# A change to a kernel

A Trainium2 kernel in raw Bass. Each change is traced through the code before it is run; then its result is given, and at the end why.

## The inputs

From the reference program:

~~~python
kernel_name = 'mk_flamingo_gated_d1_seqx_r8_361fb1'
~~~

The reference program's inputs, by name, type and shape:

~~~text
x: float32 [8, 128, 512]
ctx_4096: float32 [8, 128, 512]
mask_BxSxS2_bk0: bool [8, 128, 128]
g_xattn: float32 [1]
g_ffn: float32 [1]
L0_xattn_position_bias: float32 [32, 128, 128]
L0_xattn_ln_weight: float32 [512]
L0_xattn_w_q: float32 [4096, 512]
L0_xattn_w_k: float32 [4096, 512]
L0_xattn_w_v: float32 [4096, 512]
L0_xattn_w_out: float32 [512, 4096]
L0_ffn_W_base: float32 [512, 512]
L0_ffn_b_base: float32 [512]
L0_ffn_W_router: float32 [8, 512]
L0_ffn_A: float32 [8, 16, 512]
L0_ffn_B: float32 [8, 512, 16]
~~~

## The kernel

This version passes the check below. Parts that the changes do not touch are left out, as marked.

~~~python
from contextlib import ExitStack
import concourse.bass as bass
from concourse import mybir
F32 = mybir.dt.float32
F32R = mybir.dt.float32r
BF16 = mybir.dt.bfloat16
U8 = mybir.dt.uint8
U32 = mybir.dt.uint32
ALU = mybir.AluOpType
ACT = mybir.ActivationFunctionType
AX = mybir.AxisListType
P = 128
B = 8
D = 512
DC = D // P
H = 32
HALF = B // 2
W = HALF * P
PAIRS = H // 2
STEPS = 4 * PAIRS
E = 8
R = 16
ER = E * R
LW = ER + E
EPS = 1e-5
SCALING = 32 / R
MASKED = 1e30
WARM_UP = 30
M1, M2, M3, M4, M5, M6, M7 = range(7)
VORD = (M1, M2, M5, M6, M7, M3, M4)
UORD = (M1, M2, M6, M5, M7, M3, M4)
NP = 7
GROUPS = 4
HT = ((0, 0), (1, 1), (0, 1), (1, 0))
STEP_OF = {ht: j for j, ht in enumerate(HT)}
SLOT_PRODUCTS = ((2, 2), (1, 2), (2, 2), (1, 2))
WRING = 4
VRING = 5
ORING = 4
EARLY = 5
EARLY_PAIRS = 3
LAST_PAIRS = 4
ROUTE_SHIFTED = 3
ROUTE_STEPS = 19
X_SPLITS = {(2, 1): (0,), (2, 2): (1,), (2, 3): (2,), (2, 4): (3,), (2, 5): (4,), (2, 6): (5,), (3, 0): (6,)}
def flamingo_block(nc, x, ctx_t, mask, gates, bias, ln_w, w_qk, w_v, w_o, w_base, w_lora, w_up, b_base, out):
    v_dram = nc.dram_tensor("v_spill", (PAIRS, 2, 2, P, HALF, P), F32, kind="Internal").ap()
    at_dram = nc.dram_tensor("at_spill", (PAIRS, P, 2, 2, W), F32, kind="Internal").ap()
    stack = ExitStack()
    with stack:
        def sb(name, shape, dt=F32, on=stack):
            return on.enter_context(nc.sbuf_tensor(name, shape, dt))
        def sem(name):
            return stack.enter_context(nc.semaphore(name))
        mask8 = sb("mask8", [P, B, P], U8)
        mneg = sb("mneg", [P, B, P], BF16)
        ident = sb("ident", [P, P])
        allowed = sb("allowed", [P, B])
        lnw = sb("lnw", [P, DC])
        gate = sb("gate", [P, 2])
        tg = sb("tg", [P, 2])
        half_pow = sb("half_pow", [P, 2, HALF])
        stats = sb("stats", [P, B, 6])
        mv = sb("mv", [P, B, 2])
        scales = sb("scales", [P, 2, B])
        shift = sb("shift", [P, B])
        gated = sb("gated", [P, 2, B])
        nmax = sb("nmax", [P, HALF])
        sums = sb("sums", [P, HALF])
        rinv = sb("rinv", [P, HALF])
        expert = sb("expert", [P, E])
        first = ExitStack()
        with first:
            sb("x_pad0", [P, 9 * 2048], on=first)
            xs1 = sb("xs1", [P, HALF, D], on=first)
            sb("x_pad2", [P, 2048], on=first)
            x_raw = [sb("x_raw0", [P, HALF, D], on=first)]
            sb("x_pad1", [P, 2048], on=first)
            x_raw.append(sb("x_raw1", [P, HALF, D], on=first))
            tok = sb("tok", [P, 2 * DC * W], on=first)
            xs = sb("xs", [P, HALF, D], on=first)
            raw_v = sb("raw_v", [P, 2, 2, 2, W], on=first)
            wv = sb("wv", [P, 2, 2, 2, W], F32R, on=first)
            sv = sb("sv", [P, 2, 2, W], on=first)
            v_tmp = sb("v_tmp", [P, 2, HALF, W], on=first)
            stage = sb("stage", [P, HALF, HALF, P], on=first)
        second = ExitStack()
        cb, xb = {}, {}
# ... lines 89 to 106 left out
        with third:
# ... lines 108 to 113 left out
            sb("o_pad", [P, 1024], on=third)
            acc = sb("acc", [P, B, D], on=third)
            raw_base = sb("raw_base", [P, DC, D], on=third)
            base_hi = sb("base_hi", [P, DC, D], F32R, on=third)
# ... lines 118 to 121 left out
            raw_up = sb("raw_up", [P, D], on=third)
            up_hi = sb("up_hi", [P, D], F32R, on=third)
            up_lo = sb("up_lo", [P, D], F32R, on=third)
            bb = sb("bb", [P, D], on=third)
            xn = sb("xn", [P, 2, D], on=third)
            x1_hi = sb("x1_hi", [P, HALF, DC, P], F32R, on=third)
            x1_lo = sb("x1_lo", [P, HALF, DC, P], F32R, on=third)
            hw = sb("hw", [P, 2, P], on=third)
            hwt = sb("hwt", [P, 2, 2, P], F32R, on=third)
            lg = sb("lg", [P, 2, E], on=third)
            lmax = sb("lmax", [P, 2], on=third)
# ... lines 133 to 140 left out
        bank = [stack.enter_context(nc.psum_tensor(f"bank{n}", [P, W], F32)) for n in range(8)]
# ... lines 142 to 145 left out
        ps_o = [bank[6], bank[7], bank[0], bank[4], bank[5], bank[1], bank[2], bank[3]]
        ps_x1 = [ps_o[0], ps_o[1], ps_o[3], ps_o[4], ps_o[0], ps_o[1], ps_o[6], ps_o[7]]
        ps_lora = [ps_o[2], ps_o[5], ps_o[2], ps_o[5]]
        b11_in, a11_in, early_hi_ok, early_lo_ok = sem("b11_in"), sem("a11_in"), sem("early_hi_ok"), sem("early_lo_ok")
# ... lines 150 to 171 left out
        acc_ok, x1_ok, bn1_ok, mv1_ok, rstd1_ok, x1n_ok, x1b_ok = [
            sem(n) for n in ("acc_ok", "x1_ok", "bn1_ok", "mv1_ok", "rstd1_ok", "x1n_ok", "x1b_ok")]
# ... lines 174 to 176 left out
        hwt_ps, hwt_hi_ok, hwt_lo_ok, y_ps, y_ok = [sem(n) for n in ("hwt_ps", "hwt_hi_ok", "hwt_lo_ok", "y_ps", "y_ok")]
        stored = sem("stored")
# ... lines 179 to 181 left out
        def ctx_q(c, n):
            return ctx_raw[:, n, 2 * c:2 * c + 2, :]
        def x_q(c, n):
            return x_f[:, 2 * c:2 * c + 2, W * n:W * n + W]
        def token_source(quarter, m):
            return {M1: quarter(0, 0), M2: quarter(1, 0), M3: quarter(1, 1), M4: tt[1], M5: tt[0], M6: tt[1], M7: tt[0]}[m]
        def x_of(t):
            return x_raw[t // HALF][:, t % HALF, :]
        def by_chunk(weights):
            return weights.rearrange("p k (c n) -> p c k n", c=2)
        def by_pair(weights):
            return weights.rearrange("p c (k n) -> p c k n", k=2)
        def first_wv(c):
            return raw_v[:, 0, 0, :, 2 * P * c:2 * P * c + 2 * P]
        def first_split(n, c):
            return wv[:, 0, n, c, :].rearrange("p (k n) -> p k n", k=2)
        def raw_v_q(r, c):
            return raw_v[:, r, c, :, :]
        def wv_source(m):
            return {M1: raw_v_q(0, 0), M2: raw_v_q(0, 1), M3: sv[:, 1, :, :], M4: raw_v_q(1, 1),
                    M5: sv[:, 0, :, :], M6: sv[:, 1, :, :], M7: sv[:, 0, :, :]}[m]
        def raw_q(p, r, c):
            return raw[:, p % 2, r, :, c, :]
        def wq_source(p, m):
            return {M1: raw_q(p, 0, 0), M2: raw_q(p, 0, 1), M3: sq[:, 1, :, :], M4: raw_q(p, 1, 1),
                    M5: sq[:, 0, :, :], M6: sq[:, 1, :, :], M7: sq[:, 2, :, :]}[m]
        def cols(k):
            return slice(P * k, P * k + P)
        def v_evac(g, m, t):
            at = {M1: 0, M5: 1, M6: 2, M4: 3, M2: 0, M7: 1, M3: 2}[m]
            return (16 if m in (M1, M5, M6, M4) else 12) * g + 4 * at + t + 1
        def evac(p, m, w):
            at = {M1: 0, M6: 1, M5: 2, M4: 3, M2: 0, M7: 1, M3: 2}[m]
            return (8 if m in (M1, M5, M6, M4) else 6) * p + 2 * at + w + 1
        def unit_of(p, m):
            return NP * p + UORD.index(m)
        def three_passes(pe, dst, pairs, first=True, last=True):
            n, total = 0, 3 * len(pairs)
            for (l_hi, l_lo), (r_hi, r_lo) in pairs:
                for a, b in ((l_hi, r_hi), (l_hi, r_lo), (l_lo, r_hi)):
                    mm = pe.matmul(dst, a, b, start=first and n == 0, stop=last and n == total - 1, skip_group_check=True)
                    n += 1
            return mm
        STAGE_ORDER = (M2, M7, M3, M4)
        def stage_use(g, m):
            return 4 * g + STAGE_ORDER.index(m)
        def slot_products(s):
            if s < STEPS - 4:
                return SLOT_PRODUCTS[s % 4][0] + 1, SLOT_PRODUCTS[s % 4][1]
            return (1, 1) if s == STEPS - 4 else (0, 1)
        QUARTER = {M2: (0, 0), M7: (1, 1), M3: (0, 1), M4: (1, 0)}
        QSTEP = {m: STEP_OF[QUARTER[m]] for m in QUARTER}
        block = stack.enter_context(nc.Block())
        @block.sync
        def _(sp):
            def load_wv(g, r, c):
                own = w_v[4 * g + 2 * r:4 * g + 2 * r + 2, :, W * c:W * c + W]
                sp.dma_start(raw_v[:, r, c, :, :], own.rearrange("k p n -> p k n")).then_inc(wv_in[r][c], 16)
            def load_ctx(c, n):
                sp.dma_start(ctx_q(c, n), ctx_t[n, :, 2 * c:2 * c + 2, :]).then_inc(ctx_in[c, n], 16)
# ... lines 242 to 255 left out
            def store_v(g, m):
                r, n = QUARTER[m]
                for t in range(HALF):
                    if m == M4:
                        sp.wait_ge(va_ok, v_evac(g, m, t))
                    else:
                        sp.wait_ge(vd_ok, v_evac(g, m, t))
                    first_pair = 4 * g + 2 * r
                    dst = v_dram[first_pair:first_pair + 2, :, n, :, t, :].rearrange("q h p d -> p (q h) d")
                    sp.dma_start(dst, stage[:, t, :, :]).then_inc(v_stored[t], 16)
            def load_wq(p):
                for r in range(2):
                    sp.dma_start(raw[:, p % 2, r, :, :, :].rearrange("p w c n -> p (w c n)"),
                                 w_qk[2 * p + r, :, :]).then_inc(wq_in[p % 2][r], 16)
            def load_bias(p):
                sp.dma_start(bias_sb[:, p % 2, :, :], bias[p, :, :, :]).then_inc(bias_in[p % 2], 16)
            def load_v(s):
                h, n = HT[s % 4]
                sp.dma_start(v_sb[:, s % VRING, :, :], v_dram[s // 4, h, n, :, :, :]).then_inc(v_in[s % VRING], 16)
            for g in range(GROUPS):
                more = g + 1 < GROUPS
                store_v(g, M2)
                if more:
# ... lines 279 to 281 left out
                    load_wv(g + 1, 1, 0)
                else:
                    sp.wait_ge(xb_lo_ok, NP)
                    load_wq(0)
# ... lines 286 to 302 left out
            def load_o(q):
                for h in range(2):
                    if q:
                        sp.wait_ge(o_lo_ok, 4 * (q - 1) + 2 * h + 2)
                    sp.dma_start(raw_at[:, h, :], at_dram[q, :, h, :, :].rearrange("p t n -> p (t n)")).then_inc(o_in[h], 16)
                    sp.dma_start(raw_wo[:, h, :], w_o[q, :, D * h:D * h + D]).then_inc(o_in[h], 16)
            for p in range(PAIRS):
                if p + 2 < PAIRS:
                    sp.wait_ge(wq_lo_ok, NP * (p + 1))
                    load_wq(p + 2)
                for j in range(4):
                    s = 4 * p + j
                    h, n = HT[j]
                    sp.wait_ge(at_ok, s + 1)
                    sp.dma_start(at_dram[p, :, h, n, :], at_sb[:, s % 2, :]).then_inc(at_stored[s % 2], 16)
                    if s + VRING < STEPS:
                        sp.wait_ge(a_ps, s + 1)
                        load_v(s + VRING)
                    if j == 2 and p + 2 < PAIRS:
                        sp.wait_ge(bm_ok, 4 * p + 4)
                        load_bias(p + 2)
                    if (p, j) == (PAIRS - 2, 0):
                        sp.wait_ge(prod, 2 * (NP * (PAIRS - 1) + 1))
                        load_o(0)
                    if (p, j) == (PAIRS - 2, 1):
                        load_o(1)
                    if (p, j) == (PAIRS - 2, 3):
                        load_o(2)
                    if (p, j) == (PAIRS - 1, 1):
                        load_o(3)
            for n in range(2):
                sp.wait_ge(at_stored[n], 16 * STEPS // 2)
            load_o(4)
            sp.dma_start(acc[:, :, :], x).then_inc(x2_in, 16)
            load_o(5)
            sp.dma_start(raw_base[:, :, :].rearrange("p c n -> p (c n)"), w_base).then_inc(base_in, 16)
            load_o(6)
            sp.dma_start(raw_lora[:, :, :].rearrange("p c n -> p (c n)"), w_lora).then_inc(lora_in, 16)
            sp.dma_start(raw_up[:, :], w_up).then_inc(up_in, 16)
            sp.dma_start(bb[:, :], b_base).then_inc(bb_in, 16)
            for q in range(7, PAIRS):
                load_o(q)
            for t in range(B):
                sp.wait_ge(y_ok, t + 1)
                sp.dma_start(out[:, t, :], acc[:, t, :]).then_inc(stored, 16)
            sp.wait_ge(stored, 16 * B)
        @block.gpsimd
        def _(pool):
            pool.memset(ident[:, :], 0.0).then_inc(ident_zero, 1)
            pool.wait_ge(ident_zero, 1)
            pool.affine_select(out=ident[:, :], in_=ident[:, :], compare_op=ALU.not_equal, fill=1.0,
                               base=0, pattern=[[-1, P]], channel_multiplier=1).then_inc(ident_ok, 1)
            for e in range(E):
                pool.memset(expert[:, e:e + 1], float(e)).then_inc(consts_ok, 1)
            pool.memset(half_pow[:, :, :], -0.5).then_inc(consts_ok, 1)
            steps = [0]
            def link(op):
                op.then_inc(pool_chain, 1)
                steps[0] += 1
                pool.wait_ge(pool_chain, steps[0])
            def token_sum(n, quarter, ok, lo_ok):
                if n == 1:
                    pool.tensor_tensor(tt[0], quarter(0, 1), quarter(0, 0), ALU.subtract).then_inc(ok, 1)
                if n == 2:
                    pool.wait_ge(ok, 1)
                    pool.tensor_tensor(tt[1], quarter(1, 1), tt[0], ALU.subtract).then_inc(ok, 1)
                if n == 3:
                    pool.wait_ge(ok, 2)
                    pool.wait_ge(lo_ok, VORD.index(M5) + 1)
                    pool.tensor_tensor(tt[0], quarter(1, 1), quarter(0, 1), ALU.subtract).then_inc(ok, 1)
                if n == 4:
                    pool.wait_ge(lo_ok, VORD.index(M6) + 1)
                    pool.tensor_tensor(tt[1], quarter(1, 0), tt[1], ALU.subtract).then_inc(ok, 1)
            def rms_scales(h):
                own = slice(HALF * h, HALF * h + HALF)
                pool.wait_ge(mv_ok, HALF * h + HALF)
                mean, var = mv[:, own, 0], mv[:, own, 1]
                link(pool.tensor_scalar(scales[:, 0, own], var, EPS, 0.0, ALU.add, ALU.add))
                link(pool.tensor_scalar(scales[:, 1, own], scales[:, 0, own], EPS, 0.0, ALU.mult, ALU.add))
                link(pool.tensor_tensor(scales[:, 1, own], scales[:, 1, own], var, ALU.add))
                link(pool.tensor_tensor(scales[:, :, own], scales[:, :, own], half_pow[:, :, :], ALU.pow))
                link(pool.tensor_tensor(shift[:, own], mean, scales[:, 1, own], ALU.mult))
                pool.tensor_scalar(shift[:, own], shift[:, own], -1.0, 0.0, ALU.mult, ALU.add).then_inc(scales_ok, 1)
            pool.wait_ge(ctx_in[1, 1], 16)
            token_sum(2, ctx_q, ct_ok, cb_lo_ok)
# ... lines 388 to 393 left out
            pool.wait_ge(mask_in, 16)
            pool.tensor_scalar(mneg[:, :, :], mask8[:, :, :], -1.0, MASKED, ALU.add, ALU.mult).then_inc(mneg_ok, 1)
            pool.wait_ge(tanh_ok, 1)
            link(pool.tensor_scalar(gated[:, 0, :], scales[:, 0, :], tg[:, 0:1], -1.0, ALU.mult, ALU.mult))
            link(pool.tensor_tensor(gated[:, 1, :], mv[:, :, 0], gated[:, 0, :], ALU.mult))
            pool.tensor_scalar(gated[:, 0, :], gated[:, 0, :], -1.0, 1.0, ALU.mult, ALU.add).then_inc(gs_ok, 1)
            pool.wait_ge(xf_ok, 2 * DC)
            pool.wait_ge(xr_used, B)
# ... lines 402 to 405 left out
            def mask_step(s):
                p, j = s // 4, s % 4
                h, n = HT[j]
                if j == 0:
                    pool.wait_ge(bias_in[p % 2], 16 * (p // 2) + 16)
                if s:
                    pool.wait_ge(scored, s)
                else:
                    pool.wait_ge(mneg_ok, 1)
                head_bias = bias_sb[:, p % 2, h:h + 1, :].to_broadcast([P, HALF, P])
                pool.tensor_tensor(bm[:, :, :], head_bias, mneg[:, HALF * n:HALF * n + HALF, :], ALU.add).then_inc(bm_ok, 1)
            pool.wait_ge(wv_lo_ok, NP * GROUPS)
            mask_step(0)
# ... lines 419 to 424 left out
            def rstd1(g):
                own = slice(2 * g, 2 * g + 2)
                pool.wait_ge(mv1_ok, 2 * g + 2)
                link(pool.tensor_scalar(scales[:, 0, own], mv[:, own, 1], EPS, 0.0, ALU.add, ALU.add))
                pool.tensor_tensor(scales[:, 0, own], scales[:, 0, own], half_pow[:, 0, 0:2], ALU.pow).then_inc(rstd1_ok, 1)
            def add_bias(g):
                for t in (2 * g, 2 * g + 1):
                    pool.wait_ge(x1n_ok, t + 1)
                    pool.tensor_tensor(acc[:, t, :], acc[:, t, :], bb[:, :], ALU.add).then_inc(x1b_ok, 1)
            pool.wait_ge(bg_ok, 1)
            for g in range(4):
# ... lines 436 to 438 left out
        def _(act):
            def token_hi(i, quarter, into, sums_ok, hi_ok, loaded=None):
                m = VORD[i]
                if m in (M1, M2, M3):
                    if loaded:
                        act.wait_ge(loaded[{M1: (0, 0), M2: (1, 0), M3: (1, 1)}[m]], 16)
                else:
                    act.wait_ge(sums_ok, {M5: 1, M6: 2, M7: 3, M4: 4}[m])
                act.activation(into[m][:, 0, :, :], token_source(quarter, m), ACT.Copy).then_inc(hi_ok, 1)
            def wv_hi(v):
                g, i = divmod(v, NP)
                m = VORD[i]
                if m in (M1, M2, M4):
                    r, c = {M1: (0, 0), M2: (0, 1), M4: (1, 1)}[m]
                    act.wait_ge(wv_in[r][c], 16 * g + 16)
                else:
                    act.wait_ge(sv_ok, 4 * g + {M5: 1, M6: 2, M7: 3, M3: 4}[m])
                if v >= 2:
                    act.wait_ge(v_prod, HALF * (v - 1))
                act.activation(by_pair(wv[:, v % 2, 0, :, :]), by_chunk(wv_source(m)), ACT.Copy).then_inc(wv_hi_ok, 1)
# ... lines 459 to 478 left out
            def scale_tokens(h):
                act.wait_ge(scales_ok, h + 1)
                for n in range(HALF):
                    t = HALF * h + n
                    act.activation((xs, xs1)[h][:, n, :], x_raw[h][:, n, :], ACT.Identity, bias=shift[:, t:t + 1],
                                   scale=scales[:, 1, t:t + 1]).then_inc(xr_ok, 1)
            def transposed_tokens(h):
                act.wait_ge(xr_used, HALF * h + HALF)
                if h == 0:
                    act.wait_ge(ct_ok, 4)
                for c in range(DC):
                    act.activation(x_f[:, c, W * h:W * h + W], ps_vd[c][:, :], ACT.Copy, scale=lnw[:, c:c + 1]).then_inc(xf_ok, 1)
            def wq_hi(u):
                p, i = divmod(u, NP)
                m = UORD[i]
                if m in (M1, M2, M4):
                    act.wait_ge(wq_in[p % 2][1 if m == M4 else 0], 16 * (p // 2) + 16)
                else:
                    act.wait_ge(sq_ok, 4 * p + {M5: 1, M6: 2, M7: 3, M3: 4}[m])
# ... lines 498 to 510 left out
            for v in range(NP * GROUPS):
# ... lines 512 to 527 left out
                if (g, i) == (0, NP - 1):
                    act.wait_ge(small_in, 32)
                    act.activation(tg[:, :], gate[:, :], ACT.Tanh).then_inc(tanh_ok, 1)
                if (g, i) == (1, 2):
                    act.wait_ge(cb_lo_ok, NP)
# ... lines 533 to 560 left out
            def softmax_exp(s):
                act.wait_ge(nmax_ok, s + 1)
                for k in range(HALF):
                    last = act.activation(pr[:, s % 2, cols(k)], pr[:, s % 2, cols(k)], ACT.Exp, bias=nmax[:, k:k + 1],
                                          accum_out=sums[:, k:k + 1])
                last.then_inc(exp_ok, 1)
            def o_hi(q):
                for h in range(2):
# ... lines 569 to 573 left out
                    elif q < ORING:
                        act.wait_ge(prod, 2 * NP * PAIRS)
                    else:
                        act.wait_ge(o_pair, q - ORING + 1)
                    act.activation(at_hl[q % ORING][:, 0, h, :], raw_at[:, h, :], ACT.Copy).then_inc(o_hi_ok, 1)
# ... lines 579 to 581 left out
            def copy_attention(s):
                if s >= 0:
                    act.wait_ge(a_ps, s + 1)
                    if s >= 2:
                        act.wait_ge(at_stored[s % 2], 16 * (s // 2))
                    act.activation(at_sb[:, s % 2, :], ps_at[:, :], ACT.Copy).then_inc(at_ok, 1)
# ... lines 588 to 618 left out
            for q in range(ORING, PAIRS):
                o_hi(q)
                if q == 4:
                    act.wait_ge(x2_in, 16)
                    for t in range(B):
                        act.activation(acc[:, t, :], acc[:, t, :], ACT.Identity, bias=gated[:, 1, t:t + 1],
                                       scale=gated[:, 0, t:t + 1]).then_inc(acc_ok, 1)
                if q == 5:
                    act.wait_ge(base_in, 16)
                    act.activation(base_hi[:, :, :], raw_base[:, :, :], ACT.Copy).then_inc(ffn_hi_ok, 1)
                if q == 6:
                    act.wait_ge(lora_in, 16)
                    act.activation(lora_hi[:, :, :], raw_lora[:, :, :], ACT.Copy).then_inc(ffn_hi_ok, 1)
                    act.wait_ge(up_in, 16)
                    act.activation(up_hi[:, :], raw_up[:, :], ACT.Copy).then_inc(ffn_hi_ok, 1)
            def tokens1_hi(g):
                for t in (2 * g, 2 * g + 1):
                    act.wait_ge(x1t_ps, t + 1)
                    act.activation(x1_hi[:, t % HALF, :, :], ps_x1[t][:, :], ACT.Copy).then_inc(x1t_hi_ok, 1)
            def router_exp(g):
                act.wait_ge(route, ROUTE_STEPS * g + ROUTE_SHIFTED)
                act.activation(lg[:, :, :], lg[:, :, :], ACT.Exp).then_inc(lexp_ok, 1)
            def hwt_hi(g):
                act.wait_ge(hwt_ps, g + 1)
                if g:
                    act.wait_ge(y_ps, 2 * g)
                act.activation(hwt[:, :, 0, :], ps_lora[g][:, 0:2 * P], ACT.Copy).then_inc(hwt_hi_ok, 1)
            tokens1_hi(0)
            router_exp(0)
            tokens1_hi(1)
            hwt_hi(0)
            router_exp(1)
            tokens1_hi(2)
            hwt_hi(1)
            router_exp(2)
            tokens1_hi(3)
            hwt_hi(2)
            router_exp(3)
            hwt_hi(3)
        @block.vector
        def _(ve):
            def lo(dst, src, hi):
                return ve.tensor_tensor(dst, src, hi.bitcast(F32), ALU.subtract)
            def moments(batches, source, bn_sem, mv_sem):
                for t in batches:
                    ve.bn_stats(stats[:, t, :], source(t)).then_inc(bn_sem, 1)
                for t in batches:
                    ve.wait_ge(bn_sem, t + 1)
                    ve.bn_aggr(mv[:, t, :], stats[:, t, :]).then_inc(mv_sem, 1)
            def token_lo(i, quarter, into, hi_ok, lo_ok):
                m = VORD[i]
                ve.wait_ge(hi_ok, i + 1)
                lo(into[m][:, 1, :, :], token_source(quarter, m), into[m][:, 0, :, :]).then_inc(lo_ok, 1)
            def first_sums():
                ve.wait_ge(ctx_in[0, 1], 16)
                ve.tensor_tensor(tt[0], ctx_q(0, 1), ctx_q(0, 0), ALU.subtract).then_inc(ct_ok, 1)
                wv_sum(0, 1)
                wv_sum(0, 2)
            def wv_sum(g, n):
                if n == 1:
                    ve.wait_ge(wv_in[1][0], 16 * g + 16)
                    ve.wait_ge(wv_in[1][1], 16 * g + 16)
                    if g:
                        ve.wait_ge(wv_lo_ok, NP * (g - 1) + VORD.index(M7) + 1)
                    ve.tensor_tensor(sv[:, 0, :, :], raw_v_q(1, 0), raw_v_q(1, 1), ALU.add).then_inc(sv_ok, 1)
                if n == 2:
                    ve.wait_ge(wv_in[0][0], 16 * g + 16)
                    ve.wait_ge(sv_ok, 4 * g + 1)
                    if g:
                        ve.wait_ge(wv_lo_ok, NP * (g - 1) + VORD.index(M3) + 1)
                    ve.tensor_tensor(sv[:, 1, :, :], sv[:, 0, :, :], raw_v_q(0, 0), ALU.subtract).then_inc(sv_ok, 1)
                if n == 3:
                    ve.wait_ge(sv_ok, 4 * g + 2)
                    ve.wait_ge(wv_lo_ok, NP * g + VORD.index(M5) + 1)
                    ve.tensor_tensor(sv[:, 0, :, :], raw_v_q(0, 0), raw_v_q(1, 0), ALU.subtract).then_inc(sv_ok, 1)
                if n == 4:
                    ve.wait_ge(wv_in[0][1], 16 * g + 16)
                    ve.wait_ge(sv_ok, 4 * g + 2)
                    ve.wait_ge(wv_lo_ok, NP * g + VORD.index(M6) + 1)
                    ve.tensor_tensor(sv[:, 1, :, :], raw_v_q(0, 1), sv[:, 1, :, :], ALU.subtract).then_inc(sv_ok, 1)
            def wv_lo(v):
                ve.wait_ge(wv_hi_ok, v + 1)
                lo(by_pair(wv[:, v % 2, 1, :, :]), by_chunk(wv_source(VORD[v % NP])), by_pair(wv[:, v % 2, 0, :, :])).then_inc(wv_lo_ok, 1)
            def v_sums(v):
                g, i = divmod(v, NP)
                m = VORD[i]
                if m not in (M2, M7, M3):
                    return
                for t in range(HALF):
                    ve.wait_ge(v_prod, HALF * v + t + 1)
                    if stage_use(g, m):
                        ve.wait_ge(v_stored[t], 16 * stage_use(g, m))
                    dst = stage[:, t, :, :].rearrange("p h d -> p (h d)")
                    if m == M2:
                        ve.wait_ge(va_ok, v_evac(g, M1, t))
                        ve.tensor_tensor(dst, ps_vd[t][:, :], v_tmp[:, 0, t, :], ALU.add).then_inc(vd_ok, 1)
                    if m == M7:
                        ve.wait_ge(va_ok, v_evac(g, M5, t))
                        ve.tensor_tensor(dst, ps_va[t][:, :], v_tmp[:, 0, t, :], ALU.add).then_inc(vd_ok, 1)
                    if m == M3:
                        ve.wait_ge(va_ok, v_evac(g, M6, t))
                        ve.tensor_tensor(dst, ps_vd[t][:, :], v_tmp[:, 1, t, :], ALU.add).then_inc(vd_ok, 1)
            for c, hi_b, hi_a, n, lo_b, lo_a in ((0, early_hi_ok, early_hi_ok, 1, early_lo_ok, early_lo_ok),
                                                 (1, cb_hi_ok, wv_hi_ok, 0, cb_lo_ok, wv_lo_ok)):
                ve.wait_ge(hi_b, 1)
                lo(cb[M1][:, 1, c, :], ctx_raw[:, 0, c, :], cb[M1][:, 0, c, :]).then_inc(lo_b, 1)
                ve.wait_ge(hi_a, 1 + n)
                lo(first_split(1, c), first_wv(c), first_split(0, c)).then_inc(lo_a, 1)
            for v in range(NP * GROUPS):
                g, i = divmod(v, NP)
                if g == 0 and i + 1 < NP:
                    token_lo(i + 1, ctx_q, cb, cb_hi_ok, cb_lo_ok)
                if v + 1 < NP * GROUPS:
                    wv_lo(v + 1)
                if v == 0:
                    first_sums()
                if g and i < 2:
                    wv_sum(g, i + 1)
                v_sums(v)
                if i in (1, 2):
                    wv_sum(g, i + 2)
                if (g, i) == (0, NP - 1):
                    ve.wait_ge(x_in[0], 16)
                    moments(range(0, HALF), x_of, bn_ok, mv_ok)
                if (g, i) == (1, 1):
                    ve.wait_ge(x_in[1], 16)
                    moments(range(HALF, B), x_of, bn_ok, mv_ok)
                if (g, i) == (1, 0):
                    ve.wait_ge(mask_in, 16)
                    ve.tensor_reduce(allowed[:, :], mask8[:, :, :], AX.X, ALU.max).then_inc(allowed_ok, 1)
                for n in X_SPLITS.get((g, i), ()):
                    token_lo(n, x_q, xb, xb_hi_ok, xb_lo_ok)
            ve.wait_ge(allowed_ok, 1)
            def wq_sum(p, n):
                if n == 1:
                    ve.wait_ge(wq_in[p % 2][1], 16 * (p // 2) + 16)
                    if p:
                        ve.wait_ge(wq_lo_ok, unit_of(p - 1, M5) + 1)
                    ve.tensor_tensor(sq[:, 0, :, :], raw_q(p, 1, 0), raw_q(p, 1, 1), ALU.add).then_inc(sq_ok, 1)
                if n == 2:
                    ve.wait_ge(wq_in[p % 2][0], 16 * (p // 2) + 16)
                    ve.wait_ge(sq_ok, 4 * p + 1)
                    if p:
                        ve.wait_ge(wq_lo_ok, unit_of(p - 1, M3) + 1)
                    ve.tensor_tensor(sq[:, 1, :, :], sq[:, 0, :, :], raw_q(p, 0, 0), ALU.subtract).then_inc(sq_ok, 1)
                if n == 3:
                    if p:
                        ve.wait_ge(wq_lo_ok, unit_of(p - 1, M7) + 1)
                    ve.tensor_tensor(sq[:, 2, :, :], raw_q(p, 0, 0), raw_q(p, 1, 0), ALU.subtract).then_inc(sq_ok, 1)
                if n == 4:
# ... lines 769 to 771 left out
            def wq_lo(u):
                p, i = divmod(u, NP)
                ve.wait_ge(wq_hi_ok, u + 1)
                lo(wq[:, u % WRING, 1, :, :], wq_source(p, UORD[i]), wq[:, u % WRING, 0, :, :]).then_inc(wq_lo_ok, 1)
            def product_done(n):
# ... lines 777 to 784 left out
                if m == M2:
                    ve.wait_ge(ea_ok, evac(p, M1, w))
                    ve.tensor_tensor(dst[:, QSTEP[M2], :], ps_e[w][:, :], tmp[:, 0, w, :], ALU.add).then_inc(ed_ok, 1)
                if m == M7:
                    ve.wait_ge(ea_ok, evac(p, M5, w))
                    ve.tensor_tensor(dst[:, QSTEP[M7], :], ps_a[(2 * p + w) % 3][:, :], tmp[:, 0, w, :], ALU.add).then_inc(ed_ok, 1)
                if m == M3:
                    ve.wait_ge(ea_ok, evac(p, M6, w))
                    ve.tensor_tensor(dst[:, QSTEP[M3], :], ps_e[w][:, :], tmp[:, 1, w, :], ALU.add).then_inc(ed_ok, 1)
                if w == 1 and u + WRING < NP * PAIRS:
                    wq_lo(u + WRING)
            def scores(s):
                ve.wait_ge(s_ps, s + 1)
                ve.wait_ge(bm_ok, s + 1)
                if s >= 2:
                    ve.wait_ge(t_ps, s - 1)
                ve.tensor_tensor(pr[:, s % 2, :], ps_s[:, :], bm[:, :, :].rearrange("p b n -> p (b n)"), ALU.add).then_inc(scored, 1)
                ve.wait_ge(scored, s + 1)
                ve.tensor_reduce(nmax[:, :], pr[:, s % 2, :].rearrange("p (b k) -> p b k", b=HALF), AX.X, ALU.max,
                                 negate=True).then_inc(nmax_ok, 1)
            def probabilities(s):
                n = HT[s % 4][1]
                ve.wait_ge(exp_ok, s + 1)
                ve.reciprocal(rinv[:, :], sums[:, :]).then_inc(inv_ok, 1)
                ve.wait_ge(inv_ok, 2 * s + 1)
                ve.tensor_tensor(rinv[:, :], rinv[:, :], allowed[:, HALF * n:HALF * n + HALF], ALU.mult).then_inc(inv_ok, 1)
                ve.wait_ge(inv_ok, 2 * s + 2)
                own = pr[:, s % 2, :].rearrange("p (b k) -> p b k", b=HALF)
                ve.tensor_tensor(own, own, rinv[:, :].unsqueeze(2).to_broadcast([P, HALF, P]), ALU.mult).then_inc(pr_ok, 1)
            def o_lo(q):
                for h in range(2):
                    ve.wait_ge(o_hi_ok, 4 * q + 2 * h + 2)
                    lo(at_hl[q % ORING][:, 1, h, :], raw_at[:, h, :], at_hl[q % ORING][:, 0, h, :]).then_inc(o_lo_ok, 1)
                    lo(wo_hl[q % ORING][:, 1, h, :], raw_wo[:, h, :], wo_hl[q % ORING][:, 0, h, :]).then_inc(o_lo_ok, 1)
# ... lines 819 to 835 left out
            for p in range(PAIRS):
                for j in range(4):
                    s = 4 * p + j
                    before, after = slot_products(s)
                    if s + 1 < STEPS:
                        scores(s + 1)
                    if j == 0 and p + 1 < PAIRS:
                        wq_sum(p + 1, 4)
                    for n in range(done, done + before + after - 1):
                        product_done(n)
                    if j in (1, 2, 3) and p + 2 < PAIRS:
                        wq_sum(p + 2, j)
                    done += before + after - 1
# ... lines 849 to 858 left out
            for q in range(ORING, PAIRS):
# ... lines 860 to 863 left out
                if q == 6:
                    ve.wait_ge(ffn_hi_ok, 2)
                    lo(lora_lo[:, :, :], raw_lora[:, :, :], lora_hi[:, :, :]).then_inc(ffn_lo_ok, 1)
                    ve.wait_ge(ffn_hi_ok, 3)
                    lo(up_lo[:, :], raw_up[:, :], up_hi[:, :]).then_inc(ffn_lo_ok, 1)
                    ve.wait_ge(bb_in, 16)
                    ve.tensor_scalar(bb[:, :], bb[:, :], tg[:, 1:2], None, ALU.mult).then_inc(bg_ok, 1)
            def add_output(t):
                ve.wait_ge(o_ps, t + 1)
                ve.wait_ge(acc_ok, t + 1)
                ve.scalar_tensor_tensor(acc[:, t, :], ps_o[t][:, :], tg[:, 0:1], acc[:, t, :], ALU.mult, ALU.add).then_inc(x1_ok, 1)
                ve.wait_ge(x1_ok, t + 1)
                moments((t,), lambda t: acc[:, t, :], bn1_ok, mv1_ok)
            def center(g):
                ve.wait_ge(rstd1_ok, g + 1)
                for t in (2 * g, 2 * g + 1):
                    if t >= 2:
                        ve.wait_ge(x1t_ps, t - 1)
                    ve.tensor_scalar(xn[:, t % 2, :], acc[:, t, :], mv[:, t, 0:1], scales[:, 0, t:t + 1],
                                     ALU.subtract, ALU.mult).then_inc(x1n_ok, 1)
            def tokens1_lo(g):
                for t in (2 * g, 2 * g + 1):
                    ve.wait_ge(x1t_hi_ok, t + 1)
                    lo(x1_lo[:, t % HALF, :, :], ps_x1[t][:, :].rearrange("p (c n) -> p c n", c=DC),
                       x1_hi[:, t % HALF, :, :]).then_inc(x1t_lo_ok, 1)
            steps = [0]
            def link(op, wait=True):
                op.then_inc(route, 1)
                steps[0] += 1
                if wait:
                    ve.wait_ge(route, steps[0])
            def spread(ap, n):
                return ap.unsqueeze(2).to_broadcast([P, 2, n])
            def routing(g):
                ve.wait_ge(lora_ps, g + 1)
                lora = ps_lora[g][:, 0:2 * LW].rearrange("p (b n) -> p b n", b=2)
                link(ve.tensor_copy(lg[:, :, :], lora[:, :, ER:LW]))
                link(ve.tensor_reduce(lmax[:, :], lg[:, :, :], AX.X, ALU.max))
                link(ve.tensor_tensor(lg[:, :, :], lg[:, :, :], spread(lmax[:, :], E), ALU.subtract))
                assert steps[0] == ROUTE_STEPS * g + ROUTE_SHIFTED
                ve.wait_ge(lexp_ok, g + 1)
                link(ve.tensor_reduce(lsum[:, :], lg[:, :, :], AX.X, ALU.add))
                link(ve.reciprocal(linv[:, :], lsum[:, :]))
                link(ve.tensor_tensor(lg[:, :, :], lg[:, :, :], spread(linv[:, :], E), ALU.mult))
                for k in range(2):
                    link(ve.max(top[:, k, :], lg[:, k, :]), wait=k == 1)
                for k in range(2):
                    link(ve.max_index(top_i[:, k, :], top[:, k, :], lg[:, k, :]), wait=k == 1)
                link(ve.tensor_copy(top_f[:, :, :], top_i[:, :, 0:2]), wait=False)
                link(ve.tensor_tensor(lsum[:, :], top[:, :, 0], top[:, :, 1], ALU.add))
                link(ve.reciprocal(linv[:, :], lsum[:, :]))
                link(ve.scalar_tensor_tensor(tw[:, :, :], top[:, :, 0:2], SCALING, spread(linv[:, :], 2), ALU.mult, ALU.mult))
                numbers = expert[:, :].unsqueeze(1).to_broadcast([P, 2, E])
                for n in range(2):
                    link(ve.tensor_tensor(hot[:, n, :, :], numbers, spread(top_f[:, :, n], E), ALU.is_equal), wait=n == 1)
                for n in range(2):
                    link(ve.tensor_tensor(hot[:, n, :, :], hot[:, n, :, :], spread(tw[:, :, n], E), ALU.mult), wait=n == 1)
                link(ve.tensor_tensor(comb[:, :, :], hot[:, 0, :, :], hot[:, 1, :, :], ALU.add))
                assert steps[0] == ROUTE_STEPS * (g + 1)
                if g:
                    ve.wait_ge(hwt_ps, g)
                weight = comb[:, :, :].unsqueeze(3).to_broadcast([P, 2, E, R])
                ve.tensor_tensor(hw[:, :, :].rearrange("p b (e r) -> p b e r", e=E),
                                 lora[:, :, 0:ER].rearrange("p b (e r) -> p b e r", e=E), weight, ALU.mult).then_inc(hw_ok, 1)
            def hwt_lo(g):
                ve.wait_ge(hwt_hi_ok, g + 1)
                lo(hwt[:, :, 1, :], ps_lora[g][:, 0:2 * P].rearrange("p (b n) -> p b n", b=2), hwt[:, :, 0, :]).then_inc(hwt_lo_ok, 1)
            def finish(g):
                for t in (2 * g, 2 * g + 1):
                    ve.wait_ge(y_ps, t + 1)
                    ve.wait_ge(x1b_ok, t + 1)
                    ve.scalar_tensor_tensor(acc[:, t, :], ps_x1[t][:, :], tg[:, 1:2], acc[:, t, :], ALU.mult, ALU.add).then_inc(y_ok, 1)
            ve.wait_ge(consts_ok, E + 1)
            add_output(0)
            add_output(1)
            center(0)
            add_output(2)
            tokens1_lo(0)
            add_output(3)
            center(1)
            add_output(4)
            routing(0)
            tokens1_lo(1)
            add_output(5)
            hwt_lo(0)
            center(2)
            finish(0)
            add_output(6)
            routing(1)
            tokens1_lo(2)
            add_output(7)
            hwt_lo(1)
            center(3)
            finish(1)
            routing(2)
            tokens1_lo(3)
            hwt_lo(2)
            routing(3)
            finish(2)
            hwt_lo(3)
            finish(3)
        @block.tensor
        def _(pe):
            pe.wait_ge(ident_ok, 1)
            for _ in range(WARM_UP):
                pe.transpose(ps_vd[3][:, 0:P], ident[:, :], ident[:, :])
            def first_product():
                for c, b_ok, a_ok, n in ((0, early_lo_ok, early_lo_ok, 2), (1, cb_lo_ok, wv_lo_ok, 1)):
                    pe.wait_ge(b_ok, n)
                    pe.wait_ge(a_ok, n)
                    for t in range(HALF):
                        mm = three_passes(pe, ps_va[t][:, :], [((cb[M1][:, 0, c, cols(t)], cb[M1][:, 1, c, cols(t)]),
                                                                (wv[:, 0, 0, c, :], wv[:, 0, 1, c, :]))],
                                          first=c == 0, last=c == 1)
                        if c == 1:
                            mm.then_inc(v_prod, 1)
            def v_product(v, tokens=range(HALF)):
# ... lines 981 to 985 left out
                for t in tokens:
                    if m == M1 and g:
                        pe.wait_ge(va_ok, v_evac(g - 1, M4, t))
                    if m == M2 and g:
                        pe.wait_ge(vd_ok, v_evac(g - 1, M3, t))
                        if g == 2:
# ... lines 992 to 1000 left out
                    if m == M4:
                        pe.wait_ge(vd_ok, v_evac(g, M7, t))
                    dst = (ps_vd if m in (M2, M5, M3) else ps_va)[t]
                    three_passes(pe, dst[:, :], [((cb[m][:, 0, c, cols(t)], cb[m][:, 1, c, cols(t)]),
                                                  (wv[:, v % 2, 0, c, :], wv[:, v % 2, 1, c, :])) for c in range(2)],
                                 first=m in (M1, M2, M5)).then_inc(v_prod, 1)
            def token_transposes(h):
                if h == 0:
                    pe.wait_ge(vd_ok, v_evac(1, M3, HALF - 1))
                for n in range(HALF):
                    pe.wait_ge(xr_ok, HALF * h + n + 1)
                    for c in range(DC):
                        if h and n == 0:
                            pe.wait_ge(xf_ok, c + 1)
                        last = pe.transpose(ps_vd[c][:, cols(n)], (xs, xs1)[h][:, n, cols(c)], ident[:, :])
                    last.then_inc(xr_used, 1)
            first_product()
            for v in range(1, NP * GROUPS):
                if v == 2 * NP - 1:
# ... lines 1020 to 1022 left out
                    token_transposes(1)
                else:
                    v_product(v)
            def product(n):
# ... lines 1027 to 1032 left out
                if m == M1:
                    pe.wait_ge(xb_lo_ok, NP)
                    before = 2 * p + w - 3
                    if before >= 0:
                        pe.wait_ge(ea_ok, evac(before // 2, M4, before % 2))
                    else:
                        pe.wait_ge(vd_ok, 12 * GROUPS)
                if m == M2:
                    if p:
                        pe.wait_ge(ed_ok, evac(p - 1, M3, w))
                    else:
                        pe.wait_ge(va_ok, 16 * GROUPS)
                if m == M6:
# ... lines 1046 to 1056 left out
                three_passes(pe, dst[:, :], [((wq[:, slot, 0, w, cols(c)], wq[:, slot, 1, w, cols(c)]),
                                              (tokens[:, 0, c, :], tokens[:, 1, c, :])) for c in range(2)],
                             first=m in (M1, M2, M5)).then_inc(prod, 1)
            def scores(s):
                p, j = s // 4, s % 4
                if j == QSTEP[M4]:
                    pe.wait_ge(ea_ok, evac(p, M4, 1))
                else:
                    pe.wait_ge(ed_ok, 6 * p + 2 * j + 2)
                if s:
                    pe.wait_ge(scored, s)
                for k in range(HALF):
                    last = pe.matmul(ps_s[:, cols(k)], q_sb[:, j, cols(k)], k_sb[:, j, cols(k)], start=True, stop=True)
                last.then_inc(s_ps, 1)
            def transposes(s):
                if s:
                    pe.wait_ge(pt_ok, s)
                pe.wait_ge(pr_ok, s + 1)
                for k in range(HALF):
                    last = pe.transpose(ps_t[:, cols(k)], pr[:, s % 2, cols(k)], ident[:, :])
                last.then_inc(t_ps, 1)
            def attention(s):
                pe.wait_ge(pt_ok, s + 1)
                pe.wait_ge(v_in[s % VRING], 16 * (s // VRING) + 16)
                if s:
                    pe.wait_ge(at_ok, s)
                for k in range(HALF):
                    last = pe.matmul(ps_at[:, cols(k)], v_sb[:, s % VRING, k, :], pt_sb[:, cols(k)], start=True, stop=True)
                last.then_inc(a_ps, 1)
            def output(q, b):
                if q == 0:
                    if b == 0:
                        pe.wait_ge(ea_ok, evac(PAIRS - 2, M4, 1))
                    elif b in (1, 2):
                        pe.wait_ge(ed_ok, evac(PAIRS - 1, M3, b - 1))
                    elif b in (3, 4):
                        pe.wait_ge(ea_ok, evac(PAIRS - 1, M4, b - 3))
                    elif b == 5:
                        pe.wait_ge(scored, STEPS)
                    elif b == 6:
                        pe.wait_ge(pt_ok, STEPS)
                    else:
                        pe.wait_ge(at_ok, STEPS)
                pe.wait_ge(o_lo_ok, 4 * q + 4)
                at, wo = at_hl[q % ORING], wo_hl[q % ORING]
                return three_passes(pe, ps_o[b][:, :], [((at[:, 0, h, cols(b)], at[:, 1, h, cols(b)]),
                                                         (wo[:, 0, h, :], wo[:, 1, h, :])) for h in range(2)],
                                    first=q == 0, last=q == PAIRS - 1)
            for n in range(2 * NP):
                if n == 10:
# ... lines 1107 to 1110 left out
            for p in range(PAIRS):
                for j in range(4):
# ... lines 1113 to 1116 left out
                    if p + 1 < PAIRS:
                        for n in range(done, done + before):
                            product(n)
                    else:
                        for _ in range(2):
                            output(*early.pop(0))
                    transposes(s)
                    if p + 1 < PAIRS:
                        for n in range(done + before, done + before + after):
                            product(n)
                        done += before + after
                    else:
                        for _ in range(min(2, len(early))):
                            output(*early.pop(0))
                    attention(s)
            for q in range(PAIRS - LAST_PAIRS):
                for b in range(EARLY if q < EARLY_PAIRS else 0, B):
                    mm = output(q, b)
                mm.then_inc(o_pair, 1)
            def last_outputs(b, pairs=LAST_PAIRS):
                for q in range(PAIRS - pairs, PAIRS):
                    mm = output(q, b)
                mm.then_inc(o_ps, 1)
            def x1_transposes(t):
                pe.wait_ge(x1n_ok, t + 1)
                if t in (2, 3):
                    pe.wait_ge(x1_ok, t + 2)
                if t in (4, 5):
                    pe.wait_ge(y_ok, t - 3)
                if t in (6, 7):
                    pe.wait_ge(x1_ok, t + 1)
                for c in range(DC):
                    last = pe.transpose(ps_x1[t][:, cols(c)], xn[:, t % 2, cols(c)], ident[:, :])
                last.then_inc(x1t_ps, 1)
            def tokens1(t):
                return [(x1_hi[:, t % HALF, c, :], x1_lo[:, t % HALF, c, :]) for c in range(DC)]
            def lora(g):
                pe.wait_ge(ffn_lo_ok, 3)
                pe.wait_ge(x1_ok, 3 if g == 0 else 6)
                for t in (2 * g, 2 * g + 1):
                    pe.wait_ge(x1t_lo_ok, t + 1)
                    mm = three_passes(pe, ps_lora[g][:, LW * (t % 2):LW * (t % 2) + LW],
                                      [(tok1, (lora_hi[:, c, :], lora_lo[:, c, :])) for c, tok1 in enumerate(tokens1(t))])
                mm.then_inc(lora_ps, 1)
            def base(t, chunks=range(DC)):
                pe.wait_ge(x1t_lo_ok, t + 1)
                three_passes(pe, ps_x1[t][:, :], [(tokens1(t)[c], (base_hi[:, c, :], base_lo[:, c, :])) for c in chunks],
                             first=0 in chunks, last=False)
            def hw_transposes(g):
                pe.wait_ge(hw_ok, g + 1)
                for k in range(2):
                    last = pe.transpose(ps_lora[g][:, cols(k)], hw[:, k, :], ident[:, :])
                last.then_inc(hwt_ps, 1)
            def up(g):
                pe.wait_ge(hwt_lo_ok, g + 1)
                for t in (2 * g, 2 * g + 1):
                    three_passes(pe, ps_x1[t][:, :], [((hwt[:, t % 2, 0, :], hwt[:, t % 2, 1, :]), (up_hi[:, :], up_lo[:, :]))],
                                 first=False).then_inc(y_ps, 1)
            for b in (0, 1):
                for q in range(PAIRS - LAST_PAIRS, PAIRS - 1):
                    output(q, b)
            for b in (0, 1):
                output(PAIRS - 1, b).then_inc(o_ps, 1)
            last_outputs(2)
            x1_transposes(0)
            x1_transposes(1)
            last_outputs(3)
            lora(0)
            last_outputs(4)
            base(0)
            base(1)
            x1_transposes(2)
            x1_transposes(3)
            last_outputs(5)
            hw_transposes(0)
            lora(1)
            up(0)
            last_outputs(6)
            base(2)
            base(3)
            x1_transposes(4)
            x1_transposes(5)
            last_outputs(7)
            hw_transposes(1)
            lora(2)
            up(1)
            base(4)
            x1_transposes(6)
            x1_transposes(7)
            base(5)
            hw_transposes(2)
# ... lines 1208 to 1219 left out
    def chunks(w, n):
        w = a(w)
        return w.reshape(-1, n, DC, P).transpose(0, 3, 2, 1).reshape(-1, P, DC * n)
# ... lines 1223 to 1238 left out
def kernel(**inputs):
    import numpy as np
    import concourse.bacc as bacc
    from concourse.bass_utils import run_bass_kernel_spmd
    nc = bacc.Bacc("TRN2", target_bir_lowering=False, num_devices=1)
    arrays, args = {}, {}
    for name, array in _layouts(**inputs).items():
        array = np.ascontiguousarray(array)
        arrays[f"in_{name}"] = array
        args[name] = nc.dram_tensor(f"in_{name}", array.shape, mybir.dt.from_np(array.dtype), kind="ExternalInput").ap()
    args["out"] = nc.dram_tensor("out_y", (P, B, D), F32, kind="ExternalOutput").ap()
# ... lines 1250 to 1253 left out
~~~

## The check

Each version is built for the chip and then run in the instruction-level simulator with its race detector on. The run must end, and the outputs must be finite and agree with the reference within bounds. A version can fail by a data race, a semaphore race, a deadlock, NaN or inf, wrong values, a read of memory that it has not written, or a refusal by the build. The simulator fills memory that was never written with NaN and refuses most reads of bytes that still belong to an earlier tile.

## Change 1, to the kernel above

~~~diff
--- before.py
+++ after.py
@@ -40,6 +40,7 @@
 EARLY = 5
 EARLY_PAIRS = 3
 LAST_PAIRS = 4
+LAST_HALVES = (slice(0, D // 2), slice(D // 2, D))
 ROUTE_SHIFTED = 3
 ROUTE_STEPS = 19
 X_SPLITS = {(2, 1): (0,), (2, 2): (1,), (2, 3): (2,), (2, 4): (3,), (2, 5): (4,), (2, 6): (5,), (3, 0): (6,)}
@@ -342,10 +343,13 @@
             sp.dma_start(bb[:, :], b_base).then_inc(bb_in, 16)
             for q in range(7, PAIRS):
                 load_o(q)
-            for t in range(B):
+            for t in range(B - 1):
                 sp.wait_ge(y_ok, t + 1)
                 sp.dma_start(out[:, t, :], acc[:, t, :]).then_inc(stored, 16)
-            sp.wait_ge(stored, 16 * B)
+            for n, own in enumerate(LAST_HALVES):
+                sp.wait_ge(y_ok, B + n)
+                sp.dma_start(out[:, B - 1, own], acc[:, B - 1, own]).then_inc(stored, 16)
+            sp.wait_ge(stored, 16 * (B + 1))
         @block.gpsimd
         def _(pool):
             pool.memset(ident[:, :], 0.0).then_inc(ident_zero, 1)
@@ -673,7 +677,6 @@
                 ve.wait_ge(ctx_in[0, 1], 16)
                 ve.tensor_tensor(tt[0], ctx_q(0, 1), ctx_q(0, 0), ALU.subtract).then_inc(ct_ok, 1)
                 wv_sum(0, 1)
-                wv_sum(0, 2)
             def wv_sum(g, n):
                 if n == 1:
                     ve.wait_ge(wv_in[1][0], 16 * g + 16)
@@ -732,7 +735,7 @@
                     wv_lo(v + 1)
                 if v == 0:
                     first_sums()
-                if g and i < 2:
+                if i < 2 and v:
                     wv_sum(g, i + 1)
                 v_sums(v)
                 if i in (1, 2):
@@ -930,9 +933,11 @@
                 lo(hwt[:, :, 1, :], ps_lora[g][:, 0:2 * P].rearrange("p (b n) -> p b n", b=2), hwt[:, :, 0, :]).then_inc(hwt_lo_ok, 1)
             def finish(g):
                 for t in (2 * g, 2 * g + 1):
-                    ve.wait_ge(y_ps, t + 1)
                     ve.wait_ge(x1b_ok, t + 1)
-                    ve.scalar_tensor_tensor(acc[:, t, :], ps_x1[t][:, :], tg[:, 1:2], acc[:, t, :], ALU.mult, ALU.add).then_inc(y_ok, 1)
+                    for n, own in enumerate(LAST_HALVES if t == B - 1 else (slice(0, D),)):
+                        ve.wait_ge(y_ps, t + n + 1)
+                        ve.scalar_tensor_tensor(acc[:, t, own], ps_x1[t][:, own], tg[:, 1:2], acc[:, t, own],
+                                                ALU.mult, ALU.add).then_inc(y_ok, 1)
             ve.wait_ge(consts_ok, E + 1)
             add_output(0)
             add_output(1)
@@ -1170,8 +1175,9 @@
             def up(g):
                 pe.wait_ge(hwt_lo_ok, g + 1)
                 for t in (2 * g, 2 * g + 1):
-                    three_passes(pe, ps_x1[t][:, :], [((hwt[:, t % 2, 0, :], hwt[:, t % 2, 1, :]), (up_hi[:, :], up_lo[:, :]))],
-                                 first=False).then_inc(y_ps, 1)
+                    for own in LAST_HALVES if t == B - 1 else (slice(0, D),):
+                        three_passes(pe, ps_x1[t][:, own], [((hwt[:, t % 2, 0, :], hwt[:, t % 2, 1, :]),
+                                                             (up_hi[:, own], up_lo[:, own]))], first=False).then_inc(y_ps, 1)
             for b in (0, 1):
                 for q in range(PAIRS - LAST_PAIRS, PAIRS - 1):
                     output(q, b)
~~~

### Trace

1. Hunks.
- Hunk 1: adds `LAST_HALVES`, columns 0:256 and 256:512 of D=512.
- Hunk 2 (sync queue): stores t=0..6 whole. Token block 7 is stored in two halves on `y_ok` ≥ 8 and ≥ 9. The final wait is `stored` ≥ 144. Touches `acc`, `out`.
- Hunk 3 (VectorE): removes `wv_sum(0, 2)` from `first_sums`. Touches `sv[:, 1]`, `sv_ok`, `wv_in[0][0]`.
- Hunk 4 (VectorE): `if g and i < 2` becomes `if i < 2 and v`, so `wv_sum(0, 2)` is now issued at v=1, after `wv_lo(2)`.
- Hunk 5 (VectorE `finish`): swaps the two waits. For t=7 it issues two instructions on `y_ps` ≥ 8 and ≥ 9, reading `ps_x1[7][:, own]` and writing `acc[:, 7, own]`.
- Hunk 6 (TensorE `up`): for t=7 there are two groups of three matmuls into `ps_x1[7][:, own]`, each incrementing `y_ps`.

2. The moved `wv_sum(0, 2)`: which calls does the new condition give? At v=0, i=0, the condition is false because v is 0, and `first_sums` issues `wv_sum(0, 1)`. At v=1, i=1, it issues `wv_sum(0, 2)`, then `v_sums(1)`, then `wv_sum(0, 3)`. At v=2 comes `wv_sum(0, 4)`. At v=7 (g=1, i=0) it issues `wv_sum(1, 1)`, and at v=8 `wv_sum(1, 2)`. At v=21 and 22 it issues `wv_sum(3, 1)` and `wv_sum(3, 2)`. For g ≥ 1 nothing changes. The `sv_ok` increments still arrive in the order n = 1, 2, 3, 4, so each count keeps its meaning.

3. Can the later position deadlock? The VectorE order at v=1 is `token_lo(2)`, `wv_lo(2)`, `wv_sum(0, 2)`.
- `wv_lo(2)` waits `wv_hi_ok` ≥ 3, which is `wv_hi(2)` with `VORD[2]` = M5.
- That ScalarE copy waits `sv_ok` ≥ `4 * g + 1` = 1, raised at v=0, and `v_prod` ≥ `HALF * (v - 1)` = 4, raised by `first_product`. Neither needs `sv_ok` ≥ 2.
- The first printed ScalarE consumer of `sv_ok` ≥ 2 is `wv_hi(3)` (M6). Its VectorE follower `wv_lo(3)` is issued at v=2, after the moved call.
- `v_sums(1)` waits `v_prod` ≥ 5..8, the product v=1 (M2), whose source is `raw_v_q(0, 1)` and not `sv`.

The ScalarE loop that orders `wv_hi` against `token_hi` and the copies is left out, as is the head of `v_product`. On the printed waits there is no cycle.

4. Data hazards of the moved call. It waits `wv_in[0][0]` ≥ 16 and `sv_ok` ≥ 1 before reading `raw_v_q(0, 0)` and `sv[:, 0]`. Its new neighbour `wv_lo(2)` reads `sv[:, 0]` and writes `wv[:, 0, 1]`, so `sv[:, 0]` is only read by both. It writes `sv[:, 1]`, first read by `wv_hi(3)` behind `sv_ok` ≥ 2. The overwrite of `sv[:, 0]` in `wv_sum(0, 3)` is behind `ve.wait_ge(sv_ok, 4 * g + 2)` and `wv_lo_ok` ≥ 3. The waits removed from `first_sums` travel with the call. Did anything between the old and new positions lean on `wv_in[0][0]`? `token_lo(2)` reads `tt[0]` and `cb`, and `wv_lo(2)` reads `sv[:, 0]` and `wv`. Neither touches `raw_v[:, 0, 0]`.

5. `y_ps` counts. `up(0)` gives 1, 2; `up(1)` gives 3, 4; `up(2)` gives 5, 6. `up(3)` gives 7 for t=6, 8 for t=7 columns 0:256, and 9 for columns 256:512.
- `finish` waits `t + n + 1`: 1..7 for t=0..6, then 8 and 9.
- `hwt_hi(g)` waits `y_ps` ≥ 2g, at most 6, which is unchanged.
- The Trainium skill, "TensorE: Matmul & The Clock Gate", states that matmuls start and end in program order, so each count names one group.
- The call of `up(3)` lies in lines 1208 to 1219, which are left out.

6. `y_ok` and `stored` counts. `y_ok` runs 1..7 for t=0..6, then 8 and 9 for the halves.
- The sync queue waits `B + n` = 8 and 9 and reads exactly the half just written.
- `x1_transposes(4)` and `(5)` wait `y_ok` ≥ 1 and 2, which is unchanged.
- There are 7 + 2 = 9 stores, and 9 × 16 = 144 = `16 * (B + 1)`. Only the full total is awaited, so all data has landed.
- The store of `acc[:, 7, 0:256]` overlaps the VectorE write of `acc[:, 7, 256:512]`. These are disjoint SBUF bytes, 0..1023 and 1024..2047 of the row.
- The two DRAM destinations in `out[:, 7, :]` are disjoint too.

7. Accumulation in the halves. `base(7)` writes `ps_x1[7][:, :]` with `first=0 in chunks`, which sets the written bits on all 512 columns. `up` passes `first=False`, so all six matmuls have `start=False` and add onto the base sum in their own columns. The first half's `stop=True` clears nothing. The shapes are `hwt[:, 1, 0, :]` [128, 128] against `up_hi[:, own]` [128, 256], giving [128, 256] fp32 at byte offset 0 or 1024, which is aligned. The values are the same as before.

8. The bank. `ps_x1[7]` = `ps_o[7]` = `bank[3]`. Its shape is [128, W] with W = 4 × 128 = 512 fp32, which is 2048 bytes per partition, one whole bank. Both halves therefore lie in the same bank on all four quadrants.

Is the VectorE read of the first half ordered against the TensorE writes of the second half?
- VectorE, n=0: `ve.wait_ge(y_ps, t + n + 1)` is `y_ps` ≥ 8, raised by the third matmul of columns 0:256. It then reads `ps_x1[7][:, 0:256]`.
- TensorE, second trip of `for own in ...`: three matmuls write `ps_x1[7][:, 256:512]`. The only wait in `up` is `pe.wait_ge(hwt_lo_ok, g + 1)` at the top, already passed. No `y_ok` wait stands between the halves.
- The other VectorE wait, `x1b_ok` ≥ 8, comes from GpSimd's `add_bias`, which follows `x1n_ok` and says nothing of these matmuls.
- The previous VectorE instruction, t=6, waits only `y_ps` ≥ 7.

So the read is ordered after matmuls 1 to 3 only. Matmuls 4 to 6 are ordered neither before nor after it.

The Trainium skill, "PSUM — Partial Sum Buffer", states that a TensorE write and a VectorE read on one bank and quadrant collide even at disjoint columns. It says to guard by bank rather than by address, and that the reader can get wrong data. The passing version waited `y_ps` ≥ 8 after the whole row was written, so this overlap is new. The finding is an unordered TensorE write and VectorE read on `bank[3]`.

9. The remaining accesses in `finish(3)`. The n=1 read waits `y_ps` ≥ 9, after the last matmul into `bank[3]`. For t=6, `ps_x1[6]` = `ps_o[6]` = `bank[2]`, a different bank from the one TensorE is writing. Each `scalar_tensor_tensor` has one PSUM tensor input, with `tg[:, 1:2]` as a pointer scalar, which is legal for VectorE. Swapping the two waits leaves both ahead of the first read. No allocation grows.

10. Weighing. The reordered sum keeps its counts and forms no cycle on the printed lines. The `y_ps`, `y_ok` and `stored` totals agree, and the accumulation is intact. One fault remains, near the end of the run: the read of `ps_x1[7][:, 0:256]` behind `y_ps` ≥ 8 against the three matmuls into `ps_x1[7][:, 256:512]`. The missing order holds on every schedule, since no semaphore links the two. The bytes are disjoint, so a pass remains possible if the detector compares addresses only; the Trainium skill does not say how the detector compares them. The check counts a PSUM bank conflict as a data race, so the forecast is a race on `bank[3]`.

Verdict before the run: it fails with a data race (chance of passing: 17 in 100).

### Result

The version failed with a data race.

~~~text
PsumBankConflict: PSUM bank conflict (core 0): DVE READ(bank3) and the earlier PE WRITE(bank3) both use PSUM bank 3, partitions 0-31, and nothing orders them: the earlier instruction is PE instruction #3873 and engine DVE is only synchronized with PE instructions through #3870.
Prior Instruction I-10166 :  PE Matmult out=[dt.float32@bank3_set+256:[[512, 128], [1, 256]]] in=[dt.float32r@up_hi_set+256:[[512, 128], [1, 256]], dt.float32r@hwt_set+384:[[512, 128], [1, 128]]] start_tensor_calc=False stop_tensor_calc=True tile_size=(128, 128) tile_position=(0, 0)  update:S[y_ps]++1
Current Instruction I-5133 : DVE TensorScalarPtr wait:S[y_ps]>=8 out=[dt.float32@acc_set+3584:[[4096, 128], [1, 256]]] in=[dt.float32@bank3_set:[[512, 128], [1, 256]], dt.float32@tg_set+1:[[2, 128], [1, 1]], dt.float32@acc_set+3584:[[4096, 128], [1, 256]]] op0=AluOpType.mult reverse0=False op1=AluOpType.add reverse1=False apply_transpose=False is_tensor_scalar_addr=False is_scalar_tensor_tensor=True is_tensor_tensor_scan=False negate_second_output=False  update:S[y_ok]++1
~~~

## Trying a fix

Step 8 found it: I-5133, the DVE read behind `y_ps` ≥ 8, is ordered through PE #3870, while #3873 (I-10166) ends the three writes at bank3+256. A repair must make the first bank[3] read wait for count 9; VectorE's split and both half stores can stay.

~~~diff
--- before.py
+++ after.py
@@ -936,5 +936,5 @@
                     ve.wait_ge(x1b_ok, t + 1)
                     for n, own in enumerate(LAST_HALVES if t == B - 1 else (slice(0, D),)):
-                        ve.wait_ge(y_ps, t + n + 1)
+                        ve.wait_ge(y_ps, B + 1 if t == B - 1 else t + 1)
                         ve.scalar_tensor_tensor(acc[:, t, own], ps_x1[t][:, own], tg[:, 1:2], acc[:, t, own],
                                                 ALU.mult, ALU.add).then_inc(y_ok, 1)
~~~

Token blocks 0 to 6 keep waits 1 to 7. Both reads of block 7 now wait for 9, which `up(3)` reaches without needing VectorE's result, so no TensorE write to bank[3] stays open and no cycle forms. The `y_ok` and `stored` totals remain 9 and 144. The half stores touch bytes disjoint from the other half's update. The remaining risk is an earlier fault in left-out lines around the moved `wv_sum`, though the run reached this late read. Chance of passing: 94 in 100.

The patched version passed the check.

The run confirms that waiting for `y_ps` ≥ 9 orders both reads of `bank[3]`; the patched version was not run on a chip. It cures the fault but gives up VectorE's first half overlapping TensorE's second group, so that group's split now gates nothing. The try's "must" is too strong: TensorE's second group could instead wait for `y_ok` ≥ 8, which the first half's read raises. The forecast's "without needing VectorE's result" holds only for the results of `finish(3)`: `up(3)` waits for `hwt_lo_ok` ≥ 4, which `hwt_lo(3)` raises ahead of `finish(3)`. It also guessed at the left-out call of `up(3)`.

## Why change 1 failed

The rule comes from the Trainium skill, "PSUM — Partial Sum Buffer": two engines on one bank and quadrant collide even at disjoint columns, so the guard goes by bank. Before the change, one group wrote the whole row and only then raised the count that `finish` awaited. By that skill page, on a chip an overlap lets the run complete with status 1004, and the colliding read mostly gets wrong data. This version was not run on a chip.

The trace in hindsight. Step 8 decided it, and it holds. Step 3 rested on the left-out ScalarE loop and the head of `v_product`, step 5 on the left-out call of `up(3)`, and step 7 on the left-out call of `base(7)`. The patched version keeps the moved `wv_sum(0, 2)` and the split stores, so in the simulator those doubts close. The doubt in step 10 is settled: the detector compares banks, and objects although the columns are disjoint.

To carry over. When a matmul output is split by columns so that VectorE can start reading early, work out whether the pieces share a 2 KiB PSUM bank and quadrant. If they do, check that every TensorE write into that bank and quadrant, not only into the reader's own columns, is either covered by the reader's semaphore count or made to wait for the read.
